# A change to a kernel

A Trainium2 kernel in raw Bass for eight cores. Each change is traced through the code before it is run; then its result is given, and at the end why.

## The inputs

The reference program's inputs, by name, type and shape, before any split over the cores:

~~~text
x: float32 [32, 512, 512]
cond_1024: float32 [32, 512]
mask_BxS_bk0: bool [32, 512]
L0_cond_ada_w: float32 [512, 1536]
L0_cond_ada_b: float32 [1536]
L0_cond_ssm_w1: float32 [512, 512]
L0_cond_ssm_b1: float32 [512]
L0_cond_ssm_w2: float32 [512, 512]
L0_cond_ssm_b2: float32 [512]
L0_cond_bwd_w1: float32 [512, 512]
L0_cond_bwd_b1: float32 [512]
L0_cond_bwd_w2: float32 [512, 512]
L0_cond_bwd_b2: float32 [512]
L0_cond_ffada_w: float32 [512, 1536]
L0_cond_ffada_b: float32 [1536]
L0_cond_ff_w1: float32 [512, 1024]
L0_cond_ff_b1: float32 [1024]
L0_cond_ff_w2: float32 [1024, 512]
L0_cond_ff_b2: float32 [512]
~~~

## The kernel

This version passes the check below. Parts that the changes do not touch are left out, as marked.

~~~python
from contextlib import ExitStack
import concourse.bass as bass
from concourse import mybir
F32 = mybir.dt.float32
BF16 = mybir.dt.bfloat16
F32R = mybir.dt.float32r
U32 = mybir.dt.uint32
I32 = mybir.dt.int32
ALU = mybir.AluOpType
ACT = mybir.ActivationFunctionType
AX = mybir.AxisListType
CORES = 8
P = 128
EPS = 1e-6
DMA = 16
CAP = 288
def build(nc, x, cond, mask, ada_w, ada_b, ssm_w1, ssm_b1, ssm_w2, ssm_b2, bwd_w1, bwd_b1, bwd_w2, bwd_b2,
          ffada_w, ffada_b, ff_w1, ff_b1, ff_w2, ff_b2, out):
    B, S, D = x.shape
    T = B * S
    C = T // P
    K = D // P
    J = 4
    W = J * P
    N = C // J
    LAST = N - 1
    PER = P // B
    HID = ff_w1.shape[1]
    M = HID // P
    HALF = M // 2
    G = 3
    SLOTS = G * P
    GROUP = [min(P, CAP - P * g) for g in range(G)]
    RING = 3
# ... lines 35 to 38 left out
    assert HID == 2 * D and K == HALF == J and C == N * J and P % B == 0 and B * K == P and SLOTS - P < CAP <= SLOTS <= W
    ctx = ExitStack()
    with ctx:
        def sb(name, shape, dt=F32):
            return ctx.enter_context(nc.sbuf_tensor(name, shape, dt))
        def sem(name):
# ... lines 45 to 51 stand in the diff
        whole = sb("whole", [P, 2, W])
        xhat = sb("xhat", [P, J, D])
        x_sb = sb("x_sb", [P, 2 * J, D])
        raw = sb("raw", [P, 4, J, D])
        table_a, table_b = sb("table_a", [P, 4, D]), sb("table_b", [P, 4, D])
        scale_a, shift_a, gate_a, b2_a = [table_a[:, i, :] for i in range(4)]
        scale_b, shift_b, gate_b, gate_b2 = [table_b[:, i, :] for i in range(4)]
        with nc.sbuf_tensor("finding", [P, 4 * W], F32) as finding:
# ... lines 60 to 66 stand in the diff
        finder = finding[0:J, 3 * SLOTS:3 * SLOTS + P]
        upto_slot = finding[:, 0:SLOTS].rearrange("p (g i) -> p g i", g=G)[:, :, 0:P - 1]
        diff = finding[:, 3 * SLOTS + P:3 * SLOTS + 2 * P]
        halves = finding[:, 3 * SLOTS + 2 * P:3 * SLOTS + 2 * P + 3 * P // 2].bitcast(BF16)
        upto, before, ones = halves[:, 0:P], halves[:, P:2 * P], halves[:, 2 * P:3 * P]
# ... lines 72 to 78 stand in the diff
        mask_bf, mask_f = sb("mask_bf", [P, C], BF16), sb("mask_f", [P, C])
        totals = sb("totals", [J, P], BF16)
        col_total, edges, col_no = sb("col_total", [J, 1]), sb("edges", [J, 2]), sb("col_no", [J, 1])
        tallies = sb("tallies", [P, 2], BF16)
        slot_of, place = sb("slot_of", [P, G]), sb("place", [P, G])
        tok_no = sb("tok_no", [P, G], U32)
        unmasked = sb("unmasked", [P, J])
        over_no = sb("over_no", [P, J], U32)
        last_count, other_count = sb("last_count", [1, 1]), sb("other_count", [1, 1])
# ... lines 88 to 93 stand in the diff
        ps_x = [ctx.enter_context(nc.psum_tensor(f"ps_x{i}", [P, 512], F32)) for i in range(2)]
        norm_d = nc.dram_tensor("norm_rows", [P * J, D], F32).ap()
        ssm_d = nc.dram_tensor("ssm_rows", [CAP, D], F32).ap()
        mid_d = nc.dram_tensor("mid_rows", [T, D], F32).ap()
        x_cols = x.rearrange("b s d -> (b s) d").rearrange("(p c) d -> p c d", c=C)
        mid_cols = mid_d.rearrange("(p c) d -> p c d", c=C)
# ... lines 100 to 106 stand in the diff
        third_in = [sem(f"third_in{i}") for i in range(4)]
        ssm_in = [sem(f"ssm_in{i}") for i in range(4)]
        xa_in, norm_stored = sem("xa_in"), sem("norm_stored")
# ... lines 110 to 117 stand in the diff
            sem("first_done"), sem("table_b_set"), sem("mods_done"), sem("tables_ready"), sem("gate_b2_ready"),
            sem("b2_summed"))
        w1_hi_ready, w1_lo_ready, w2_hi_ready, w2_lo_ready = (
            sem("w1_hi_ready"), sem("w1_lo_ready"), sem("w2_hi_ready"), sem("w2_lo_ready"))
        ring_hi_ready, ring_lo_ready, ring_used = sem("ring_hi_ready"), sem("ring_lo_ready"), sem("ring_used")
        dve_step, waited = sem("dve_step"), sem("waited")
        mask_ready, totals_ps, totals_ready, ranks_ps, col_hot_ready, found_ps, tok_ready = (
            sem("mask_ready"), sem("totals_ps"), sem("totals_ready"), sem("ranks_ps"), sem("col_hot_ready"),
            sem("found_ps"), sem("tok_ready"))
        counts_ready, over_ready, over_zeroed, over_gated = (
            sem("counts_ready"), sem("over_ready"), sem("over_zeroed"), sem("over_gated"))
# ... lines 129 to 134 stand in the diff
                self.stats_done = sem(f"{tag}_stats_done")
                self.mean_done = sem(f"{tag}_mean_done")
                self.var_ready = sem(f"{tag}_var_ready")
                self.rstd_ready = sem(f"{tag}_rstd_ready")
                self.scaled = sem(f"{tag}_scaled")
                self.xhat_ready = sem(f"{tag}_xhat_ready")
                self.x_turned = sem(f"{tag}_x_turned")
                self.y_hi_ready = sem(f"{tag}_y_hi_ready")
                self.y_lo_ready = sem(f"{tag}_y_lo_ready")
                self.h_summed = sem(f"{tag}_h_summed")
                self.h_hi_ready = sem(f"{tag}_h_hi_ready")
                self.h_lo_ready = sem(f"{tag}_h_lo_ready")
                self.o_summed = sem(f"{tag}_o_summed")
                self.biased = sem(f"{tag}_biased")
                self.gated = sem(f"{tag}_gated")
                self.out_ready = sem(f"{tag}_out_ready")
        a, b, g_ = Pipe("a"), Pipe("b"), Pipe("g")
        block = ctx.enter_context(nc.Block())
        last_halves = [(ps_o[J - 1][:, 0:D // 2], slice(0, D // 2)), (ps_x[0][:, 0:D // 2], slice(D // 2, D))]
# ... lines 154 to 159 stand in the diff
            eng.wait_ge(counts_ready, 1)
            return eng.value_load(counts[0:1, 0:1], min_val=0, max_val=T * T)
        def to_all(vec):
            return vec.rearrange("(o d) -> o d", o=1).to_broadcast([P, vec.shape[0]])
        def to_rows(vec):
            return vec.rearrange("(o d) -> o d", o=1).to_broadcast([B, vec.shape[0]])
        def third(w, c):
            return w.rearrange("(k p) (c n) -> c p k n", p=P, c=3)[c]
# ... lines 168 to 175 left out
        def ring_raw(i):
            part = [3, 0, 1, 2][i // HALF]
            if i < M:
                return raw[:, part, :, P * (i % HALF):P * (i % HALF) + P]
            return raw[:, part, i % HALF, :]
        xa, xc, over, ssm_rows = raw[:, 2, :, :], raw[:, 2, 0:G, :], raw[:, 3, :, :], raw[:, 0, 0:G, :]
        thirds = [x_tile(1), xhat[:, :, :], raw[:, 0, :, :], raw[:, 1, :, :]]
        tables = [gate_b, scale_a, shift_a, gate_a]
        third_banks = [ps_o[0], ps_o[1], ps_x[0], ps_x[1]]
        @block.sync
# ... lines 186 to 204 stand in the diff
            def load_x(t):
                sp.dma_start(x_tile(t), x_cols[:, J * t:J * t + J, :]).then_inc(x_in[t - 1], DMA)
            sp.wait_ge(zeroed, 2)
            for to, vec in ((gate_b, ffada_b[2 * D:3 * D]), (scale_a, ada_b[D:2 * D]), (shift_a, ada_b[0:D]),
                            (gate_a, ada_b[2 * D:3 * D])):
                sp.dma_start(to[0:B, :], to_rows(vec)).then_inc(rows_in, DMA)
            def load_third(i, w, c):
                sp.dma_start(thirds[i], third(w, c)).then_inc(third_in[i], DMA)
            load_third(0, ffada_w, 2)
            sp.wait_ge(b.x_turned, K)
            load_third(1, ada_w, 1)
            sp.wait_ge(w1_lo_ready, HALF)
            load_third(2, ada_w, 0)
            sp.wait_ge(w1_lo_ready, M)
            load_third(3, ada_w, 2)
            sp.dma_start(b2_a, to_all(ssm_b2)).then_inc(b2_in, DMA)
            sp.dma_start(gate_b2, to_all(bwd_b2)).then_inc(b2_in, DMA)
            sp.wait_ge(w2_lo_ready, HALF)
# ... lines 223 to 235 stand in the diff
            def store_out(t):
                sp.wait_ge(b.out_ready, J * t + J)
                sp.dma_start(out_cols[:, J * t:J * t + J, :], x_tile(t)).then_inc(out_stored[t], DMA)
# ... lines 239 to 241 left out
            sp.wait_ge(a.x_turned, K)
            sp.dma_start(raw[:, 2, :, :], w2_rows(bwd_w2)).then_inc(ssm_in[3], DMA)
# ... lines 244 to 251 left out
            for j in range(J - 1):
                sp.wait_ge(b.out_ready, J * LAST + j + 1)
                sp.dma_start(out_cols[:, J * LAST + j, :], x_tile(LAST)[:, j, :]).then_inc(out_stored[LAST], DMA)
            for i, (_, part) in enumerate(last_halves):
                sp.wait_ge(b.out_ready, C + i)
                sp.dma_start(out_cols[:, C - 1, part], x_tile(LAST)[:, J - 1, part]).then_inc(out_stored[LAST], DMA)
            sp.wait_ge(out_stored[2], DMA)
            sp.wait_ge(out_stored[LAST], DMA * (J - 1 + len(last_halves)))
            with sp.If(masked > CAP):
                sp.sem_inc(again, 1)
                for r, (first, second) in enumerate((((ssm_w1, bwd_w1), (ssm_w2, bwd_w2)),
# ... lines 263 to 266 left out
                    for i, w in enumerate((*first, *second)):
                        if r:
                            sp.wait_ge(again_lo, 2 * M)
                        sp.dma_start(raw[:, i, :, :], w1_columns(w) if i < 2 else w2_rows(w)).then_inc(again_raw, DMA)
                    for t in range(N):
# ... lines 272 to 274 left out
                        of = mid_cols if r else x_cols
                        sp.dma_start(x_tile(0), of[:, J * t:J * t + J, :]).then_inc(again_in, DMA)
                        sp.wait_ge(g_.out_ready, J * s + J)
                        to = out_cols if r else mid_cols
                        sp.dma_start(to[:, J * t:J * t + J, :], x_tile(0)).then_inc(again_stored, DMA)
                sp.wait_ge(again_stored, DMA * 2 * N)
        @block.gpsimd
        def _(pool):
            def count_up(to, pattern, base, per_partition):
                nc.gpsimd.iota(to, pattern=pattern, base=base, channel_multiplier=per_partition,
                               allow_small_or_imprecise_dtypes=True).then_inc(consts_set, 1)
            nc.gpsimd.memset(ident, 0.0).then_inc(zeros_set, 1)
            nc.gpsimd.memset(minus_half[:, :], -0.5).then_inc(consts_set, 1)
            pool.wait_ge(zeros_set, 1)
            nc.gpsimd.affine_select(out=ident, in_=ident, compare_op=ALU.not_equal, fill=1.0, base=0,
                                    pattern=[[-1, P]], channel_multiplier=1).then_inc(ident_ready, 1)
            count_up(diff, [[1, P]], 0, -1)
# ... lines 292 to 297 stand in the diff
                for i, (first, end) in enumerate(((0, J - 1), (J - 1, J))):
                    pool.wait_ge(pipe.var_ready, 2 * t + i + 1)
                    nc.gpsimd.tensor_tensor(out=rstd[:, first:end], in0=var_eps[:, first:end],
                                            in1=minus_half[:, first:end], op=ALU.pow).then_inc(pipe.rstd_ready, 1)
            power(b, 0)
            for m in range(M):
                pool.wait_ge(w1_hi_ready, m + 1)
                nc.gpsimd.tensor_tensor(w1_cut(w1_lo, m), raw_w1(m), w1_cut(w1_hi, m).bitcast(F32), ALU.subtract
                                        ).then_inc(w1_lo_ready, 1)
# ... lines 307 to 311 left out
            nc.gpsimd.tensor_tensor(b2_a, b2_a, gate_b2, ALU.add).then_inc(b2_summed, 1)
# ... lines 313 to 322 left out
            for i in range(2 * M):
                pool.wait_ge(ring_hi_ready, i + 1)
                if i < M:
                    to, cut = ring_w1(ring_lo, i), ring_w1(ring_hi, i)
                else:
                    to, cut = ring_lo[:, i % RING, :], ring_hi[:, i % RING, :]
                nc.gpsimd.tensor_tensor(to, ring_raw(i), cut.bitcast(F32), ALU.subtract).then_inc(ring_lo_ready, 1)
# ... lines 330 to 332 left out
            wait_alone(pool, over_ready, 1)
            wait_alone(pool, rows_stored, G * DMA)
# ... lines 335 to 345 left out
        def _(act):
            act.dma_start(cond_sb, cond).then_inc(cond_in, DMA)
            act.wait_ge(cond_in, DMA)
            nc.scalar.activation(silu_sb, cond_sb, ACT.Silu).then_inc(silu_done, 1)
            with nc.allow_non_contiguous_dma(reason="rows of 512 bytes"):
# ... lines 351 to 359 stand in the diff
            def cut(to, of):
                return nc.scalar.activation(to, of, ACT.Copy)
            def cut_w1(m):
                cut(w1_cut(w1_hi, m), raw_w1(m)).then_inc(w1_hi_ready, 1)
            def cut_w2(m):
                act.wait_ge(w2_in[m // HALF], DMA)
                cut(w2_hi[:, m, :], raw_w2(m)).then_inc(w2_hi_ready, 1)
            def cut_input(pipe, t, banks=(0, 1, 0, 1), of=ps_x, width=W):
                for k in range(K):
                    act.wait_ge(pipe.x_turned, K * t + k + 1)
                    cut(y_hi[:, k, 0:width], of[banks[k]][:, 0:width]).then_inc(pipe.y_hi_ready, 1)
            def cut_hidden(pipe, s, b1, func, width=W, between=lambda m: None):
                for m in range(M):
                    act.wait_ge(pipe.h_summed, M * s + m + 1)
                    if m >= 2:
                        act.wait_ge(pipe.h_lo_ready, M * s + m - 1)
                    summed = ps_h[m % 2][:, 0:width]
                    nc.scalar.activation(whole[:, m % 2, 0:width], summed, func, bias=b1[:, m:m + 1])
                    nc.scalar.activation(h_hi[:, m, 0:width], summed, func, bias=b1[:, m:m + 1]
# ... lines 379 to 397 stand in the diff
                    if i < HALF:
                        act.wait_ge(w1_in[2], DMA)
                        cut_w1(HALF + i)
# ... lines 401 to 403 left out
            for i in range(4):
                act.wait_ge(mods_done, i + 1)
                if tables[i] is scale_a:
                    last = nc.scalar.activation(tables[i], third_banks[i][:, :], ACT.Identity, bias=one[:, 0:1])
                else:
                    last = cut(tables[i], third_banks[i][:, :])
                last.then_inc(tables_ready, 1)
# ... lines 411 to 441 left out
            with act.If(masked > CAP):
                act.wait_ge(again, 1)
                for r in range(2):
# ... lines 445 to 447 left out
                    for m in range(M):
                        cut(w1_cut(w1_hi, m), raw_w1(m)).then_inc(again_hi, 1)
                    for m in range(M):
                        cut(w2_hi[:, m, :], raw_w2(m)).then_inc(again_hi, 1)
# ... lines 452 to 456 left out
        def _(dve):
            steps = [0]
            def link(ins):
# ... lines 460 to 466 stand in the diff
                def variance(first, end):
                    dve.wait_ge(pipe.mean_done, J * t + end)
                    nc.vector.tensor_scalar(var_eps[:, first:end], mean_var[:, first:end, 1], EPS, None, ALU.add
                                            ).then_inc(pipe.var_ready, 1)
                for j in range(J + 1):
                    if j < J:
                        if arrived:
                            dve.wait_ge(arrived[j], DMA)
                        nc.vector.bn_stats(stats[:, j, :], tokens[:, j, :]).then_inc(pipe.stats_done, 1)
                    if j:
                        dve.wait_ge(pipe.stats_done, J * t + j)
                        nc.vector.bn_aggr(mean_var[:, j - 1, :], stats[:, j - 1, :]).then_inc(pipe.mean_done, 1)
                    if j == J - 1:
                        variance(0, j)
                    if j == J:
                        variance(j - 1, j)
            def scale(pipe, t, tokens, to, by):
                dve.wait_ge(pipe.mean_done, J * t + J)
                for j in range(J):
                    nc.vector.scalar_tensor_tensor(out=to[:, j, :], in0=tokens[:, j, :], scalar=mean_var[:, j, 0:1],
                                                   in1=by, op0=ALU.subtract, op1=ALU.mult).then_inc(pipe.scaled, 1)
# ... lines 488 to 493 left out
            def low_input(pipe, t, banks=(0, 1, 0, 1), of=ps_x, width=W):
                for k in range(K):
                    dve.wait_ge(pipe.y_hi_ready, K * t + k + 1)
                    nc.vector.tensor_tensor(y_lo[:, k, 0:width], of[banks[k]][:, 0:width],
                                            y_hi[:, k, 0:width].bitcast(F32), ALU.subtract
                                            ).then_inc(pipe.y_lo_ready, 1)
# ... lines 500 to 526 left out
            def find_3():
# ... lines 528 to 533 left out
                nc.vector.scalar_tensor_tensor(out=col_hot, in0=slot_no, scalar=edges[:, 0:1], in1=in_col,
                                               op0=ALU.is_ge, op1=ALU.mult).then_inc(col_hot_ready, 1)
                nc.vector.tensor_tensor(over_no[:, :], ps_h[1][:, 3 * P:3 * P + J], unmasked[:, :], ALU.add
                                        ).then_inc(over_ready, 1)
            def find_4():
                dve.wait_ge(found_ps, 1)
                found = ps_x[0][:, 0:SLOTS].rearrange("p (g i) -> p g i", g=G)
                slots = slot_of[:, :].rearrange("p (g o) -> p g o", o=1)
                link(nc.vector.tensor_tensor(upto_slot, found[:, :, 0:P - 1], slots.to_broadcast([P, G, P - 1]),
                                             ALU.is_le))
                link(nc.vector.tensor_reduce(place[:, :], upto_slot, AX.X, ALU.add))
                nc.vector.scalar_tensor_tensor(out=tok_no[:, :], in0=place[:, :], scalar=float(J),
                                               in1=found[:, :, P - 1], op0=ALU.mult, op1=ALU.add
                                               ).then_inc(tok_ready, 1)
            find_1()
            dve.wait_ge(cond_turned, 1)
# ... lines 550 to 592 stand in the diff
                                        ).then_inc(b.biased, 1)
            def gate_sub(t, j, summed, part=slice(0, D)):
                nc.vector.tensor_tensor(summed, summed, gate_b[:, part], ALU.mult).then_inc(b.gated, 1)
            def add_sub(t, j, summed, part=slice(0, D), more=0):
                dve.wait_ge(b.gated, J * t + j + 1 + more)
                to = x_tile(t)[:, j, part]
                nc.vector.tensor_tensor(to, summed, to, ALU.add).then_inc(b.out_ready, 1)
            def gate_tile(t):
                dve.wait_ge(b.biased, t + 1)
                dve.wait_ge(b.o_summed, t + 1)
                for j in range(J):
                    gate_sub(t, j, ps_o[j][:, :])
                for j in range(J):
                    add_sub(t, j, ps_o[j][:, :])
            low_hidden(b, 0, between_0)
# ... lines 608 to 620 stand in the diff
            measure(a, 0, xa)
            dve.wait_ge(tables_ready, 4)
            scale(a, 0, xa, xa, scale_a)
            dve.wait_ge(ff_b2_in, DMA)
            nc.vector.tensor_tensor(gate_b2, gate_b2, gate_b, ALU.mult).then_inc(gate_b2_ready, 1)
            dve.wait_ge(gate_b2_ready, 1)
            based(0)
            low_input(b, 1)
# ... lines 629 to 637 left out
            dve.wait_ge(b.biased, 2)
# ... lines 639 to 693 left out
            with dve.If(masked > CAP):
                dve.wait_ge(again, 1)
                for r in range(2):
# ... lines 697 to 704 left out
                    for t in range(N):
# ... lines 706 to 714 left out
                        for j in range(J):
                            if r:
                                nc.vector.tensor_tensor(ps_o[j][:, :], ps_o[j][:, :], gate_b, ALU.mult
                                                        ).then_inc(g_.biased, 1)
                                dve.wait_ge(g_.biased, J * s + j + 1)
# ... lines 720 to 724 left out
                            else:
                                nc.vector.tensor_tensor(ps_o[j][:, :], ps_o[j][:, :], b2_a, ALU.add
                                                        ).then_inc(g_.biased, 1)
                                dve.wait_ge(g_.biased, J * s + j + 1)
                                nc.vector.tensor_tensor(ps_o[j][:, :], ps_o[j][:, :], gate_a, ALU.mult
                                                        ).then_inc(g_.gated, 1)
                                dve.wait_ge(g_.gated, J * s + j + 1)
                                nc.vector.scalar_tensor_tensor(
                                    out=tokens[:, j, :], in0=ps_o[j][:, :], scalar=mask_f[:, J * t + j:J * t + j + 1],
                                    in1=tokens[:, j, :], op0=ALU.mult, op1=ALU.add).then_inc(g_.out_ready, 1)
                dve.wait_ge(again_in, DMA)
        @block.tensor
# ... lines 737 to 743 stand in the diff
            for k in range(K):
                last = nc.tensor.transpose(ps_h[0][:, B * k:B * k + B], silu_sb[:, P * k:P * k + P], ident[0:B, 0:B])
            last.then_inc(cond_turned, 1)
            column = mask_bf[:, C - J:C]
# ... lines 748 to 790 stand in the diff
                if k >= 2:
                    pe.wait_ge(pipe.y_lo_ready, K * t + k - 1)
                for j in range(J):
                    last = nc.tensor.transpose(ps_x[k % 2][:, P * j:P * j + P], xhat[:, j, P * k:P * k + P], ident)
                last.then_inc(pipe.x_turned, 1)
            def turn_slots(k):
                if k >= 2:
                    pe.wait_ge(a.y_lo_ready, k - 1)
                for g in range(G):
                    n = GROUP[g]
                    if k == 0:
                        pe.wait_ge(xc_in[g], DMA)
# ... lines 803 to 824 stand in the diff
                nc.tensor.matmul(to, hi, w2_lo[:, m, part], start=False, stop=False)
                return nc.tensor.matmul(to, lo, w2_hi[:, m, part], start=False, stop=(m == M - 1))
            def layer2(pipe, s, turn, turn_after=TURN_AFTER):
                for m in range(M):
                    if pipe is b and s == 0:
                        pe.wait_ge(w2_lo_ready, m + 1)
                    pe.wait_ge(pipe.h_lo_ready, M * s + m + 1)
                    for j in range(J):
                        last = add_products(j, m, ps_o[j][:, :])
                    if m == M - 1:
# ... lines 835 to 853 stand in the diff
            pe.wait_ge(tok_ready, 1)
            later_strips(2)
            later_table(0)
# ... lines 857 to 869 left out
            for m in range(M):
                if m >= 2:
                    pe.wait_ge(a.h_hi_ready, m - 1)
                pe.wait_ge(ring_lo_ready, m + 1)
                cut_hi, cut_lo = ring_w1(ring_hi, m), ring_w1(ring_lo, m)
                for k in range(K):
                    if m == 0:
                        pe.wait_ge(a.y_lo_ready, k + 1)
                    to, hi, lo = ps_h[m % 2][:, 0:CAP], y_hi[:, k, 0:CAP], y_lo[:, k, 0:CAP]
                    nc.tensor.matmul(to, cut_hi[:, k, :], hi, start=(k == 0), stop=False)
                    nc.tensor.matmul(to, cut_hi[:, k, :], lo, start=False, stop=False)
                    last = nc.tensor.matmul(to, cut_lo[:, k, :], hi, start=False, stop=(k == K - 1))
                last.then_inc(a.h_summed, 1)
            pe.wait_ge(b.out_ready, J + G)
            for m in range(M):
                pe.wait_ge(ring_lo_ready, M + m + 1)
                pe.wait_ge(a.h_lo_ready, m + 1)
                cut_hi, cut_lo = ring_hi[:, (M + m) % RING, :], ring_lo[:, (M + m) % RING, :]
                for g in range(G):
                    n = GROUP[g]
                    hi, lo, to = h_hi[:, m, P * g:P * g + n], h_lo[:, m, P * g:P * g + n], ps_o[g][0:n, :]
                    nc.tensor.matmul(to, hi, cut_hi, start=(m == 0), stop=False)
                    nc.tensor.matmul(to, hi, cut_lo, start=False, stop=False)
                    last = nc.tensor.matmul(to, lo, cut_hi, start=False, stop=(m == M - 1))
# ... lines 894 to 901 left out
            for j in range(J - 1):
                for m in range(M):
                    if j == 0:
                        pe.wait_ge(b.h_lo_ready, M * LAST + m + 1)
                    last = add_products(j, m, ps_o[j][:, :])
                last.then_inc(b.o_summed, 1)
            for bank, part in last_halves:
                for m in range(M):
                    last = add_products(J - 1, m, bank, part)
# ... lines 911 to 926 left out
def kernel(**inputs):
# ... lines 928 to 931 left out
    rows, length, features = x.shape
# ... lines 933 to 947 left out
    for core in range(CORES):
# ... lines 949 to 951 left out
~~~

## The check

Each version is built for the chip and then run in the instruction-level simulator with its race detector on. The run must end, and the outputs must be finite and agree with the reference within bounds. A version can fail by a data race, a semaphore race, a deadlock, NaN or inf, wrong values, a read of memory that it has not written, or a refusal by the build. The simulator fills memory that was never written with NaN and refuses most reads of bytes that still belong to an earlier tile.

## Change 1, to the kernel above

~~~diff
--- before.py
+++ after.py
@@ -45,7 +45,7 @@
             return ctx.enter_context(nc.semaphore(name))
         w1_hi, w1_lo = sb("w1_hi", [P, K, HID], F32R), sb("w1_lo", [P, K, HID], F32R)
         w2_hi, w2_lo = sb("w2_hi", [P, M, D], F32R), sb("w2_lo", [P, M, D], F32R)
-        with nc.sbuf_tensor("early", [P, 2 * K * D + P], F32) as first:
+        with nc.sbuf_tensor("early", [P, 2 * K * D + 2 * D + P], F32) as first:
             pass
         h_hi, h_lo = sb("h_hi", [P, M, W], F32R), sb("h_lo", [P, M, W], F32R)
         y_hi, y_lo = sb("y_hi", [P, K, W], F32R), sb("y_lo", [P, K, W], F32R)
@@ -60,7 +60,8 @@
             pass
         ring_hi, ring_lo = sb("ring_hi", [P, RING, D], F32R), sb("ring_lo", [P, RING, D], F32R)
         early = first[:, 0:2 * K * D].rearrange("p (i k n) -> p i k n", i=2, k=K)
-        biases = first[0:2 * M, 2 * K * D:2 * K * D + P]
+        bias_rows = first[0:1, 2 * K * D:2 * K * D + 2 * D]
+        biases = first[0:2 * M, 2 * K * D + 2 * D:2 * K * D + 2 * D + P]
         slot_no = finding[0:J, 0:SLOTS]
         in_col = finding[0:J, SLOTS:2 * SLOTS]
         col_hot = finding[0:J, 2 * SLOTS:3 * SLOTS]
@@ -72,7 +73,7 @@
         cond_sb, silu_sb = whole[0:B, 0, :], whole[0:B, 1, :]
         siluT, spread = sb("siluT", [P, K, B]), sb("spread", [P, P])
         ident = sb("ident", [P, P])[:, :]
-        one = sb("one", [P, 1])
+        one, ones_row = sb("one", [P, 1]), sb("ones_row", [1, B])
         b1_all = sb("b1_all", [P, 2 * M])
         b1_b, b1_a = b1_all[:, 0:M], b1_all[:, M:2 * M]
         mask_u8 = sb("mask_u8", [P, C], mask.dtype)
@@ -88,6 +89,7 @@
         counts = sb("counts", [1, 1], I32)
         spare = sb("spare", [P, 1])
         stats, mean_var = sb("stats", [P, J, 6]), sb("mean_var", [P, J, 2])
+        minus_mean = sb("minus_mean", [P, J])
         var_eps, minus_half, rstd = sb("var_eps", [P, J]), sb("minus_half", [P, J]), sb("rstd", [P, J])
         ps_o = [ctx.enter_context(nc.psum_tensor(f"ps_o{j}", [P, 512], F32)) for j in range(J)]
         ps_h = [ctx.enter_context(nc.psum_tensor(f"ps_h{i}", [P, 512], F32)) for i in range(2)]
@@ -100,7 +102,7 @@
         out_cols = out.rearrange("b s d -> (b s) d").rearrange("(p c) d -> p c d", c=C)
         mask_in, cond_in, first_rows_in, rows_in, b1_in, b2_in, ff_b2_in = (
             sem("mask_in"), sem("cond_in"), sem("first_rows_in"), sem("rows_in"), sem("b1_in"), sem("b2_in"), sem("ff_b2_in"))
-        x0_in = [sem(f"x0_in{i}") for i in range(2)]
+        x0_in = [sem(f"x0_in{j}") for j in range(J)]
         x_in = [sem(f"x_in{t}") for t in range(1, N)]
         early_in = [sem(f"early_in{i}") for i in range(4)]
         w1_in, w2_in = [sem(f"w1_in{i}") for i in range(3)], [sem(f"w2_in{i}") for i in range(2)]
@@ -110,8 +112,8 @@
         xc_in = [sem(f"xc_in{g}") for g in range(G)]
         rows_stored, over_in = sem("rows_stored"), [sem(f"over_in{j}") for j in range(J)]
         out_stored = [sem(f"out_stored{t}") for t in range(N)]
-        consts_set, zeros_set, ident_ready, first_zeroed, zeroed = (
-            sem("consts_set"), sem("zeros_set"), sem("ident_ready"), sem("first_zeroed"), sem("zeroed"))
+        consts_set, zeros_set, ident_ready, ones_ready, zeroed = (
+            sem("consts_set"), sem("zeros_set"), sem("ident_ready"), sem("ones_ready"), sem("zeroed"))
         silu_done, cond_turned, siluT_ready, b1_turned, b1_ready = (
             sem("silu_done"), sem("cond_turned"), sem("siluT_ready"), sem("b1_turned"), sem("b1_ready"))
         first_done, table_b_set, mods_done, tables_ready, gate_b2_ready, b2_summed = (
@@ -129,6 +131,8 @@
         again, again_raw, again_hi, again_lo, again_in, again_stored = (
             sem("again"), sem("again_raw"), sem("again_hi"), sem("again_lo"), sem("again_in"), sem("again_stored"))
         centred, x3_fixed = sem("centred"), sem("x3_fixed")
+        plus_one, means_ready, first_parts, first_ready = (
+            sem("plus_one"), sem("means_ready"), sem("first_parts"), sem("first_ready"))
         spread_ready, parts_done, parts_ready = sem("spread_ready"), sem("parts_done"), sem("parts_ready")
         class Pipe:
             def __init__(self, tag):
@@ -154,6 +158,8 @@
         def wait_alone(eng, semaphore, value):
             eng.wait_ge(semaphore, value)
             eng.sem_inc(waited, 1)
+        def half(i):
+            return slice(D // 2 * i, D // 2 * i + D // 2)
         def x_tile(t):
             return x_sb[:, J * (t % 2):J * (t % 2) + J, :]
         def outside(eng):
@@ -186,19 +192,19 @@
         def _(sp):
             sp.dma_start(mask_u8[:, :], mask.rearrange("b s -> (b s)").rearrange("(p c) -> p c", c=C)
                          ).then_inc(mask_in, DMA)
-            for i in range(2):
-                sp.dma_start(x_sb[:, 2 * i:2 * i + 2, :], x_cols[:, 2 * i:2 * i + 2, :]).then_inc(x0_in[i], DMA)
-            for i in range(4):
-                c, k = (1, 0)[i // 2], K // 2 * (i % 2)
-                sp.dma_start(early[:, i // 2, k:k + K // 2, :], third(ffada_w, c)[:, k:k + K // 2, :]
-                             ).then_inc(early_in[i], DMA)
+            sp.dma_start(bias_rows[0:1, :], ffada_b[0:2 * D].rearrange("(o d) -> o d", o=1)).then_inc(first_rows_in, DMA)
+            for j in range(J):
+                sp.dma_start(x_sb[:, j, :], x_cols[:, j, :]).then_inc(x0_in[j], DMA)
             def w1_columns(w):
                 return w.rearrange("(k p) n -> p k n", p=P)
             def w2_rows(w):
                 return w.rearrange("(m p) n -> p m n", p=P)
-            for i in range(2):
-                sp.dma_start(raw[:, 0, :, 2 * P * i:2 * P * i + 2 * P],
-                             w1_columns(ff_w1[:, 2 * P * i:2 * P * i + 2 * P])).then_inc(w1_in[i], DMA)
+            def load_early(h):
+                for i, c in enumerate((1, 0)):
+                    sp.dma_start(early[:, i, :, half(h)], third(ffada_w, c)[:, :, half(h)]).then_inc(early_in[2 * h + i], DMA)
+            for h in range(2):
+                load_early(h)
+                sp.dma_start(raw[:, 0, :, half(h)], w1_columns(ff_w1[:, half(h)])).then_inc(w1_in[h], DMA)
             sp.dma_start(raw[:, 1, :, :], w1_columns(ff_w1[:, D:HID])).then_inc(w1_in[2], DMA)
             sp.dma_start(raw[:, 2, :, :], w2_rows(ff_w2[0:D, :])).then_inc(w2_in[0], DMA)
             sp.dma_start(raw[:, 3, :, :], w2_rows(ff_w2[D:HID, :])).then_inc(w2_in[1], DMA)
@@ -223,13 +229,13 @@
             sp.dma_start(xa, x_cols[:, J * LAST:J * LAST + J, :]).then_inc(xa_in, DMA)
             sp.wait_ge(w2_lo_ready, M)
             sp.dma_start(raw[:, 3, :, :], w1_columns(ssm_w1)).then_inc(ssm_in[0], DMA)
-            sp.wait_ge(parts_done, 3)
+            sp.wait_ge(parts_done, 1)
             load_x(1)
             sp.wait_ge(b2_summed, 1)
             sp.dma_start(gate_b2, to_all(ff_b2)).then_inc(ff_b2_in, DMA)
-            sp.wait_ge(parts_done, 5)
+            sp.wait_ge(parts_done, 3)
             sp.dma_start(raw[:, 0, :, :], w1_columns(bwd_w1)).then_inc(ssm_in[1], DMA)
-            sp.wait_ge(parts_done, 6)
+            sp.wait_ge(parts_done, 4)
             sp.dma_start(raw[:, 1, :, :], w2_rows(ssm_w2)).then_inc(ssm_in[2], DMA)
             sp.wait_ge(a.xhat_ready, J)
             sp.dma_start(norm_d.rearrange("(p j) d -> p j d", j=J), xa).then_inc(norm_stored, DMA)
@@ -292,6 +298,9 @@
             count_up(slot_no, [[1, SLOTS]], 0, 0)
             count_up(col_no[:, :], [[0, 1]], 0, 1)
             count_up(slot_of[:, :], [[P, G]], 0, 1)
+            pool.wait_ge(first_rows_in, DMA)
+            nc.gpsimd.tensor_scalar(bias_rows[0:1, D:2 * D], bias_rows[0:1, D:2 * D], 1.0, None, ALU.add
+                                    ).then_inc(plus_one, 1)
             nc.gpsimd.memset(table_a[:, 0:3, :], 0.0).then_inc(zeroed, 1)
             nc.gpsimd.memset(gate_b, 0.0).then_inc(zeroed, 1)
             def power(pipe, t):
@@ -351,9 +360,6 @@
                 act.dma_start(biases[0:M, :], ff_b1.rearrange("(m p) -> m p", p=P)).then_inc(b1_in, DMA)
                 act.dma_start(biases[M:M + HALF, :], ssm_b1.rearrange("(m p) -> m p", p=P)).then_inc(b1_in, DMA)
                 act.dma_start(biases[M + HALF:2 * M, :], bwd_b1.rearrange("(m p) -> m p", p=P)).then_inc(b1_in, DMA)
-            act.wait_ge(first_zeroed, 1)
-            act.dma_start(scale_b[0:B, :], to_rows(ffada_b[D:2 * D])).then_inc(first_rows_in, DMA)
-            act.dma_start(shift_b[0:B, :], to_rows(ffada_b[0:D])).then_inc(first_rows_in, DMA)
             def load_table(func):
                 act.wait_ge(consts_set, 1)
                 nc.scalar.activation(spare[:, :], minus_half[:, 0:1], func)
@@ -379,19 +385,49 @@
                                          ).then_inc(pipe.h_hi_ready, 1)
                     between(m)
             load_table(ACT.Gelu_apprx_tanh)
+            act.wait_ge(ident_ready, 1)
+            for k in range(K):
+                rows = slice(B * k, B * k + B)
+                cut(spread[rows, :].rearrange("p (b q) -> p b q", q=PER),
+                    ident[rows, rows].rearrange("p (b o) -> p b o", o=1).to_broadcast([B, B, PER])
+                    ).then_inc(spread_ready, 1)
+            def copy_parts(n):
+                i, h = n % 2, n // 2
+                act.wait_ge(first_parts, n + 1)
+                cut(whole[:, i, half(h)], ps_x[i][:, half(h)]).then_inc(first_ready, 1)
+            def centre(j):
+                nc.scalar.activation(xhat[:, j, :], x_tile(0)[:, j, :], ACT.Identity, bias=minus_mean[:, j:j + 1]
+                                     ).then_inc(centred, 1)
+            def turned_high(k):
+                act.wait_ge(b.x_turned, k + 1)
+                cut(y_hi[:, k, :], ps_o[k][:, :]).then_inc(b.y_hi_ready, 1)
+            copy_parts(0)
+            act.wait_ge(means_ready, 1)
+            centre(0)
+            centre(1)
+            copy_parts(1)
+            centre(2)
+            centre(3)
             act.wait_ge(w1_in[0], DMA)
             cut_w1(0)
             cut_w1(1)
-            for k in range(K):
-                act.wait_ge(b.x_turned, k + 1)
-                cut(y_hi[:, k, :], ps_o[k][:, :]).then_inc(b.y_hi_ready, 1)
+            copy_parts(2)
+            act.wait_ge(b.scaled, J)
+            cut(scale_b[:, half(0)], ps_h[0][:, half(0)]).then_inc(table_b_set, 1)
+            turned_high(0)
+            act.wait_ge(b.xhat_ready, 2)
+            cut(shift_b[:, half(0)], ps_h[1][:, half(0)]).then_inc(table_b_set, 1)
+            turned_high(1)
+            copy_parts(3)
+            act.wait_ge(b.scaled, 2 * J)
+            cut(scale_b[:, half(1)], ps_x[0][:, half(0)]).then_inc(table_b_set, 1)
+            turned_high(2)
+            turned_high(3)
+            act.wait_ge(b.xhat_ready, K)
+            cut(shift_b[:, half(1)], ps_x[1][:, half(0)]).then_inc(table_b_set, 1)
             act.wait_ge(w1_in[1], DMA)
             cut_w1(2)
             cut_w1(3)
-            act.wait_ge(b.scaled, J)
-            nc.scalar.activation(scale_b, ps_x[0][:, :], ACT.Identity, bias=one[:, 0:1]).then_inc(table_b_set, 1)
-            act.wait_ge(b.xhat_ready, J)
-            cut(shift_b, ps_x[1][:, :]).then_inc(table_b_set, 1)
             act.wait_ge(b1_ready, 1)
             def cut_weights(m):
                 for i in (2 * m, 2 * m + 1):
@@ -460,7 +496,7 @@
                 steps[0] += 1
                 ins.then_inc(dve_step, 1)
                 dve.wait_ge(dve_step, steps[0])
-            nc.vector.memset(table_b[:, 0:2, :], 0.0).then_inc(first_zeroed, 1)
+            nc.vector.memset(ones_row[:, :], 1.0).then_inc(ones_ready, 1)
             nc.vector.memset(one[:, :], 1.0)
             nc.vector.memset(ones, 1.0)
             def measure(pipe, t, tokens, arrived=None):
@@ -550,43 +586,43 @@
             nc.vector.tensor_copy(siluT[:, :, :], ps_h[0][:, 0:K * B].rearrange("p (k b) -> p k b", k=K)
                                   ).then_inc(siluT_ready, 1)
             find_2()
-            dve.wait_ge(ident_ready, 1)
-            for k in range(K):
-                rows = slice(B * k, B * k + B)
-                nc.vector.tensor_copy(
-                    spread[rows, :].rearrange("p (b q) -> p b q", q=PER),
-                    ident[rows, rows].rearrange("p (b o) -> p b o", o=1).to_broadcast([B, B, PER])
-                ).then_inc(spread_ready, 1)
-            measure(b, 0, x_tile(0), [x0_in[j // 2] for j in range(J)])
+            measure(b, 0, x_tile(0), x0_in)
+            dve.wait_ge(b.mean_done, J)
+            nc.vector.tensor_scalar(minus_mean[:, :], mean_var[:, :, 0], -1.0, None, ALU.mult).then_inc(means_ready, 1)
             find_3()
-            for j in range(J):
-                dve.wait_ge(b.rstd_ready, 1 + (j == J - 1))
-                nc.vector.tensor_scalar(xhat[:, j, :], x_tile(0)[:, j, :], mean_var[:, j, 0:1], rstd[:, j:j + 1],
-                                        ALU.subtract, ALU.mult).then_inc(centred, 1)
+            dve.wait_ge(b1_turned, 1)
+            nc.vector.tensor_copy(b1_all[:, :], ps_o[3][:, 0:2 * M]).then_inc(b1_ready, 1)
             def add_parts(i, bank, rows):
                 nc.vector.tensor_tensor(whole[:, i % 2, :], bank[:, :], rows, ALU.add).then_inc(parts_ready, 1)
-            dve.wait_ge(first_rows_in, 2 * DMA)
-            dve.wait_ge(parts_done, 1)
-            add_parts(0, ps_x[0], scale_b)
-            dve.wait_ge(b1_turned, 1)
-            nc.vector.tensor_copy(b1_all[:, :], ps_h[1][:, 0:2 * M]).then_inc(b1_ready, 1)
-            dve.wait_ge(first_done, 1)
-            for j in range(J):
-                dve.wait_ge(centred, j + 1)
-                nc.vector.scalar_tensor_tensor(out=xhat[:, j, :], in0=ps_x[0][:, :], scalar=1.0, in1=xhat[:, j, :],
-                                               op0=ALU.add, op1=ALU.mult).then_inc(b.scaled, 1)
-            dve.wait_ge(parts_done, 2)
-            add_parts(1, ps_x[1], shift_b)
-            dve.wait_ge(b.scaled, J)
-            for k in range(K):
-                dve.wait_ge(first_done, 2 if k == 0 else 3)
-                part = xhat[:, :, P * k:P * k + P]
-                shift = (ps_h[1][:, 0:P] if k == 0 else ps_x[1][:, P * k:P * k + P])
-                nc.vector.tensor_tensor(part, part, shift.rearrange("p (o n) -> p o n", o=1).to_broadcast([P, J, P]),
-                                        ALU.add).then_inc(b.xhat_ready, 1)
-            low_input(b, 0, range(K), ps_o)
+            def scale_half(h, by):
+                dve.wait_ge(first_done, 2 * h + 1)
+                for j in range(J):
+                    dve.wait_ge(centred, j + 1)
+                    dve.wait_ge(b.rstd_ready, 1 + (j == J - 1))
+                    part = xhat[:, j, half(h)]
+                    nc.vector.scalar_tensor_tensor(out=part, in0=part, scalar=rstd[:, j:j + 1], in1=by, op0=ALU.mult,
+                                                   op1=ALU.mult).then_inc(b.scaled, 1)
+            def shift_half(h, plus):
+                dve.wait_ge(first_done, 2 * h + 2)
+                dve.wait_ge(b.scaled, J * h + J)
+                for i in range(K // 2):
+                    part = xhat[:, :, half(h)][:, :, P * i:P * i + P]
+                    row = plus[:, P * i:P * i + P].rearrange("p (o n) -> p o n", o=1)
+                    nc.vector.tensor_tensor(part, part, row.to_broadcast([P, J, P]), ALU.add).then_inc(b.xhat_ready, 1)
+            def turned_low(k):
+                dve.wait_ge(b.y_hi_ready, k + 1)
+                nc.vector.tensor_tensor(y_lo[:, k, :], ps_o[k][:, :], y_hi[:, k, :].bitcast(F32), ALU.subtract
+                                        ).then_inc(b.y_lo_ready, 1)
+            scale_half(0, ps_h[0][:, half(0)])
+            shift_half(0, ps_h[1][:, half(0)])
+            turned_low(0)
+            scale_half(1, ps_x[0][:, half(0)])
+            turned_low(1)
+            shift_half(1, ps_x[1][:, half(0)])
+            turned_low(2)
+            turned_low(3)
             def between_0(m):
-                if m == 1:
+                if m == 2:
                     find_4()
             def based(t):
                 nc.vector.tensor_tensor(x_tile(t), x_tile(t), table_b[:, 3:4, :].to_broadcast([P, J, D]), ALU.add
@@ -608,13 +644,13 @@
             dve.wait_ge(rows_in, 4 * DMA)
             dve.wait_ge(b.h_lo_ready, M)
             for i in range(4):
-                dve.wait_ge(parts_done, 3 + i)
+                dve.wait_ge(parts_done, 1 + i)
                 if i >= 2:
                     dve.wait_ge(mods_done, i - 1)
                 add_parts(i, third_banks[i], tables[i])
             dve.wait_ge(x_in[0], DMA)
             measure(b, 1, x_tile(1))
-            dve.wait_ge(table_b_set, 2)
+            dve.wait_ge(table_b_set, 4)
             scale(b, 1, x_tile(1), xhat, scale_b)
             normal(b, 1, xhat, shift_b)
             dve.wait_ge(xa_in, DMA)
@@ -737,7 +773,7 @@
         def _(pe):
             def idle_matmuls(n):
                 for _ in range(n):
-                    nc.tensor.matmul(ps_h[0][:, 0:P], ident, ident, start=True, stop=True)
+                    nc.tensor.matmul(ps_o[2][:, 0:P], ident, ident, start=True, stop=True)
             pe.wait_ge(ident_ready, 1)
             idle_matmuls(4)
             pe.wait_ge(silu_done, 1)
@@ -748,43 +784,54 @@
             pe.wait_ge(mask_ready, 4)
             nc.tensor.matmul(ps_h[1][:, P:P + 2], ones, tallies[:, :], start=True, stop=True)
             nc.tensor.matmul(ps_h[1][0:J, 0:P], column, ones, start=True, stop=True).then_inc(totals_ps, 1)
-            pe.wait_ge(siluT_ready, 1)
             pe.wait_ge(counts_ready, 1)
             nc.tensor.matmul(ps_h[1][0:J, 2 * P:3 * P], column, upto, start=True, stop=False)
             nc.tensor.matmul(ps_h[1][0:J, 2 * P:3 * P], before[0:J, 0:J], totals[:, :], start=False, stop=True)
             nc.tensor.matmul(ps_h[1][:, 3 * P:3 * P + J], before, column, start=True, stop=False)
             nc.tensor.matmul(ps_h[1][:, 3 * P:3 * P + J], totals[:, :], before[0:J, 0:J], start=False, stop=True
                              ).then_inc(ranks_ps, 1)
-            idle_matmuls(10)
-            def strips(to, of, arrived):
+            pe.wait_ge(b1_in, 3 * DMA)
+            nc.tensor.transpose(ps_o[3][:, 0:2 * M], biases, ident[0:2 * M, 0:2 * M]).then_inc(b1_turned, 1)
+            idle_matmuls(4)
+            def strips(to, of, biased=None):
                 for k in range(K):
-                    if k % 2 == 0:
-                        pe.wait_ge(arrived[k // 2], DMA)
-                    last = nc.tensor.matmul(to[B * k:B * k + B, :], siluT[:, k, :], of[:, k, :], start=True, stop=True,
-                                            tile_position=(0, B * k))
-                last.then_inc(parts_done, 1)
+                    last = nc.tensor.matmul(to[B * k:B * k + B, :], siluT[:, k, :], of[:, k, :], start=(k != biased),
+                                            stop=True, tile_position=(0, B * k))
+                return last
             def spread_parts(i, to, part=slice(0, D)):
                 return nc.tensor.matmul(to, spread[:, :], whole[:, i % 2, part], start=True, stop=True)
-            strips(ps_x[0], early[:, 0, :, :], early_in[0:2])
-            pe.wait_ge(b1_in, 3 * DMA)
-            pe.wait_ge(over_ready, 1)
-            nc.tensor.transpose(ps_h[1][:, 0:2 * M], biases, ident[0:2 * M, 0:2 * M]).then_inc(b1_turned, 1)
-            pe.wait_ge(spread_ready, K)
-            pe.wait_ge(parts_ready, 1)
-            spread_parts(0, ps_x[0][:, :]).then_inc(first_done, 1)
-            idle_matmuls(2)
-            strips(ps_x[1], early[:, 1, :, :], early_in[2:4])
-            idle_matmuls(2)
-            pe.wait_ge(parts_ready, 2)
-            pe.wait_ge(b1_ready, 1)
-            spread_parts(1, ps_h[1][:, 0:P], slice(0, P)).then_inc(first_done, 1)
-            spread_parts(1, ps_x[1][:, :]).then_inc(first_done, 1)
-            for k in range(K):
+            def first_strips(n):
+                i, h = n % 2, n // 2
+                row = bias_rows[0:1, (D, 0)[i]:(D, 0)[i] + D]
+                nc.tensor.matmul(ps_x[i][B * i:B * i + B, half(h)], ones_row[0:1, :], row[:, half(h)], start=True,
+                                 stop=False, tile_position=(0, B * i))
+                pe.wait_ge(early_in[n], DMA)
+                strips(ps_x[i][:, half(h)], early[:, i, :, half(h)], i).then_inc(first_parts, 1)
+            def first_table(n, to):
+                pe.wait_ge(first_ready, n + 1)
+                spread_parts(n % 2, to, half(n // 2)).then_inc(first_done, 1)
+            def turn_first(k):
                 pe.wait_ge(b.xhat_ready, k + 1)
                 for j in range(J):
                     last = nc.tensor.transpose(ps_o[k][:, P * j:P * j + P], xhat[:, j, P * k:P * k + P], ident)
                 last.then_inc(b.x_turned, 1)
-                idle_matmuls(1)
+            pe.wait_ge(ones_ready, 1)
+            pe.wait_ge(plus_one, 1)
+            pe.wait_ge(siluT_ready, 1)
+            first_strips(0)
+            pe.wait_ge(spread_ready, K)
+            first_table(0, ps_h[0][:, half(0)])
+            first_strips(1)
+            idle_matmuls(2)
+            pe.wait_ge(over_ready, 1)
+            first_table(1, ps_h[1][:, half(0)])
+            idle_matmuls(3)
+            first_strips(2)
+            turn_first(0)
+            first_table(2, ps_x[0][:, half(0)])
+            turn_first(1)
+            first_strips(3)
+            first_table(3, ps_x[1][:, half(0)])
             def turn_chunk(pipe, t, k):
                 if k == 0:
                     pe.wait_ge(pipe.xhat_ready, J * t + J)
@@ -803,22 +850,42 @@
                     last = nc.tensor.transpose(ps_x[k % 2][:, P * g:P * g + n], xc[0:n, g, P * k:P * k + P],
                                                ident[0:n, 0:n])
                 last.then_inc(a.x_turned, 1)
-            def layer1(pipe, s, between=lambda m: None):
+            def input_products(m, k):
+                cut_hi, cut_lo = w1_hi[:, k, P * m:P * m + P], w1_lo[:, k, P * m:P * m + P]
+                to, hi, lo = ps_h[m % 2][:, :], y_hi[:, k, :], y_lo[:, k, :]
+                nc.tensor.matmul(to, cut_hi, hi, start=(k == 0), stop=False)
+                nc.tensor.matmul(to, cut_hi, lo, start=False, stop=False)
+                return nc.tensor.matmul(to, cut_lo, hi, start=False, stop=(k == K - 1))
+            def layer1(pipe, s):
                 for m in range(M):
                     if m >= 2:
                         pe.wait_ge(pipe.h_hi_ready, M * s + m - 1)
-                    if pipe is b and s == 0:
-                        pe.wait_ge(w1_lo_ready, m + 1)
                     for k in range(K):
                         if m == 0:
                             pe.wait_ge(pipe.y_lo_ready, K * s + k + 1)
-                        cut_hi, cut_lo = w1_hi[:, k, P * m:P * m + P], w1_lo[:, k, P * m:P * m + P]
-                        to, hi, lo = ps_h[m % 2][:, :], y_hi[:, k, :], y_lo[:, k, :]
-                        nc.tensor.matmul(to, cut_hi, hi, start=(k == 0), stop=False)
-                        nc.tensor.matmul(to, cut_hi, lo, start=False, stop=False)
-                        last = nc.tensor.matmul(to, cut_lo, hi, start=False, stop=(k == K - 1))
+                        last = input_products(m, k)
                     last.then_inc(pipe.h_summed, 1)
-                    between(m)
+            def layer1_first():
+                for h in range(2):
+                    for m in range(2):
+                        if h == 0:
+                            pe.wait_ge(w1_lo_ready, m + 1)
+                            pe.wait_ge(table_b_set, m + 1)
+                        for k in range(2 * h, 2 * h + 2):
+                            pe.wait_ge(b.y_lo_ready, k + 1)
+                            last = input_products(m, k)
+                        if h == 0:
+                            turn_first(2 + m)
+                        else:
+                            last.then_inc(b.h_summed, 1)
+                for m in range(2, M):
+                    pe.wait_ge(b.h_hi_ready, m - 1)
+                    pe.wait_ge(w1_lo_ready, m + 1)
+                    for k in range(K):
+                        last = input_products(m, k)
+                    last.then_inc(b.h_summed, 1)
+                    if m == 2:
+                        find_slots()
             def add_products(j, m, to, part=slice(0, D)):
                 hi, lo = h_hi[:, m, P * j:P * j + P], h_lo[:, m, P * j:P * j + P]
                 nc.tensor.matmul(to, hi, w2_hi[:, m, part], start=(m == 0), stop=False)
@@ -835,19 +902,19 @@
                         last.then_inc(pipe.o_summed, 1)
                     if m in turn_after:
                         turn(turn_after.index(m))
-            def find_slots(m):
-                if m == 1:
-                    pe.wait_ge(table_b_set, 2)
-                    pe.wait_ge(col_hot_ready, 1)
-                    for g in range(G):
-                        last = nc.tensor.matmul(ps_x[0][:, P * g:P * g + P], col_hot[:, P * g:P * g + P], finder,
-                                                start=True, stop=True)
-                    last.then_inc(found_ps, 1)
-            layer1(b, 0, find_slots)
+            def find_slots():
+                pe.wait_ge(table_b_set, 4)
+                pe.wait_ge(col_hot_ready, 1)
+                for g in range(G):
+                    last = nc.tensor.matmul(ps_x[0][:, P * g:P * g + P], col_hot[:, P * g:P * g + P], finder,
+                                            start=True, stop=True)
+                last.then_inc(found_ps, 1)
+            layer1_first()
             def later_strips(i):
-                strips(third_banks[i], thirds[i], (third_in[i], third_in[i]))
+                pe.wait_ge(third_in[i], DMA)
+                strips(third_banks[i], thirds[i]).then_inc(parts_done, 1)
             def later_table(i):
-                pe.wait_ge(parts_ready, 3 + i)
+                pe.wait_ge(parts_ready, 1 + i)
                 spread_parts(i, third_banks[i][:, :]).then_inc(mods_done, 1)
             later_strips(0)
             later_strips(1)
~~~

### Trace

1. Inventory, in diff order.
- `early` grows by 2*D floats; `bias_rows` is new and `biases` moves up.
- New `ones_row`, `minus_mean`; `x0_in` has J semaphores.
- `first_zeroed` becomes `ones_ready`; new `plus_one`, `means_ready`, `first_parts`, `first_ready`; new `half`.
- SP: bias row load, x by column, early weights by half, `parts_done` waits 3/5/6 become 1/3/4.
- Pool: adds 1 to the scale bias.
- ACT: bias DMAs removed; spread, part copies, centring, turned cuts and four `table_b_set`.
- DVE: table memset gone, `scale_half`/`shift_half`/`turned_low`, `b1` from `ps_o[3]`, `find_4` at m 2, renumbered parts.
- PE: idle work goes to `ps_o[2]`; `first_strips`, `first_table`, `turn_first`, `layer1_first`, moved `find_slots`.

2. Sizes. `B * K == P` and K = J = 4 give B = 32, PER = 4; the bank width W = 512 matches D = 512, so M = 8. `early` is now 5248 floats = 20992 B. The block frees it, and `h_hi` (16384 B) with the start of `h_lo` takes the same bytes. Can hidden writes hit live bias data? They follow `h_summed`, incremented by PE after all `first_strips` and the `biases` transpose; TensorE matmuls complete in program order. That alias closes. Beyond it, the new tensors' own sizes are only 128 + 16 B per partition.

3. Bias route. SP loads `bias_rows[0:1, :]`; Pool waits `first_rows_in` 16, adds 1.0 to columns D:2D, raises `plus_one`; PE waits for it and `ones_ready`. For n=0, i=0 takes row D:2D (scale), n=1 takes 0:D (shift). The K=1 matmul writes quadrant i with `start=True`, then `strips` uses `start=(k != biased)`, so only quadrant i accumulates. Does a start in quadrant 0 erase quadrant 1's bits when i=1? The Trainium skill's PSUM page limits the clear to the quadrants written, so no. Operands start at partition 0, matching row position 0. Spread sums the four quadrants, so the bias enters once.

4. First PE/ACT handshakes. n=0: `first_parts` 1, ACT copies `ps_x[0]` half 0 into `whole[:, 0, half(0)]`, `first_ready` 1, PE spreads into `ps_h[0]`, `first_done` 1. The old `cond_sb`/`silu_sb` bytes in `whole` are free because PE passed `silu_done` and transposed `silu_sb` before `first_parts`. `ps_h[0]` is free through `siluT_ready`; `ps_h[1]` through `over_ready`. n=2 writes `ps_x[0]` half 1 after `first_ready` 1; its spread to half 0 waits `first_ready` 3. n=3 treats `ps_x[1]` likewise. No overlap in a bank.

5. DVE/ACT on table banks. DVE reads `ps_h[0]` in `scale_half(0)`; ACT waits `b.scaled` J = 4 before cutting it. `ps_h[1]` waits `xhat_ready` 2. `ps_x[0]` waits `b.scaled` 8, `ps_x[1]` waits `xhat_ready` 4. PE overwrites `ps_h[0]`, `ps_h[1]` after `table_b_set` 1 and 2. These readers are separated. Each DVE operation has one PSUM tensor.

6. Could the interleave deadlock? PE `turn_first(0)` needs `xhat_ready` 1, which needs `first_done` 2, already issued. `turn_first(1)` sits behind `first_table(2)`, needing ACT `copy_parts(2)`, which precedes `turned_high(0)`. ACT `copy_parts(3)` follows `turned_high(1)` and needs `first_strips(3)`, which follows `turn_first(1)`. DVE `turned_low(1)` then needs `y_hi_ready` 2, satisfied. PE `layer1_first` h=0 needs `y_lo_ready` 1 and 2, then `turn_first(2)` needs `xhat_ready` 3 from `first_done` 4. The remaining turns follow. No cycle.

7. Layer 1 split: k=0,1 into `ps_h[0]`, a transpose into `ps_o[2]`, k=0,1 into `ps_h[1]`, a transpose into `ps_o[3]`, then k=2,3 with `start=False`. The transposes use other banks, so the bits survive. `ps_o[3]` held b1, read by DVE long before `xhat_ready` 4 on its in-order queue. `find_slots` waits `table_b_set` 4, so `ps_x[0]` is free.

8. Totals of reused semaphores. `parts_done` ends at 4, `parts_ready` at 4, `table_b_set` at 4: the printed waits match. `b.x_turned`, `b.y_hi_ready`, `b.y_lo_ready` and `b.xhat_ready` each end tile 0 at 4, as K*t and J*t require. `b.scaled` differs: `scale_half` runs twice, each with J increments of `b.scaled`, so tile 0 leaves 8 instead of 4.

9. Who counts on `b.scaled` later? Tile 1 runs `scale(b, 1, x_tile(1), xhat, scale_b)`, whose four instructions increment `pipe.scaled`, and then `normal(b, 1, xhat, shift_b)`, which must read `xhat` on the same engine. The body of `normal` is in the left-out lines 488 to 493. What can its threshold be? In the passing code the semaphore held 4 + 4 = 8 after `scale(b, 1, ...)`, so any satisfiable wait there is at most 8. It now holds 8 before `scale(b, 1, ...)` issues its first instruction. Any such wait is already met. For tile 2 the old total is 12, and 12 is already reached before its scale begins.

10. Does something else order the pair? `rstd_ready` comes from Pool through `var_ready`, raised in `measure`, before `scale`. `mean_done` is also earlier. The printed waits between are absent. The VectorE page of the Trainium skill says the DRAIN does not make a same-engine read-after-write safe; the code itself waits on `b.scaled` before `shift_half`, and `link` exists for the same reason. The writes by `scale` to `xhat[:, j, :]` and the reads and rewrites by `normal` are left unordered. The only reservation is that the wait in `normal` is not printed, yet `pipe.scaled` has no other printed generic consumer.

11. Weighing. Handshakes of tile 0 hold, as does the alias of `early`. The doubled `b.scaled` count leaves tile 1's wait stale on every schedule, which should be reported as a data race on `xhat` before any output is compared. The forecast is a data race, with the unseen wait line as the remaining doubt.

Verdict before the run: it fails with a data race (chance of passing: 14 in 100).

### Result

The version failed with a data race.

~~~text
RaceCondition: Single-core race (core 0)
READ(xhat) without proper synchronization with prior op WRITE(xhat) which is DVE instruction #77, but this READ is only synchronized with DVE instructions through #75.
Prior Instruction I-1188 : DVE TensorScalarPtr wait:S[b_mean_done]>=8 out=[dt.float32@xhat_set:[[2048, 128], [1, 512]]] in=[dt.float32@x_sb_set+2048:[[4096, 128], [1, 512]], dt.float32@mean_var_set:[[8, 128], [1, 1]], dt.float32@table_b_set:[[2048, 128], [1, 512]]] op0=AluOpType.subtract reverse0=False op1=AluOpType.mult reverse1=False apply_transpose=False is_tensor_scalar_addr=False is_scalar_tensor_tensor=True is_tensor_tensor_scan=False negate_second_output=False  update:S[b_scaled]++1
Current Instruction I-1194 : DVE TensorScalarPtr wait:S[b_scaled]>=5 out=[dt.float32@xhat_set:[[2048, 128], [1, 512]]] in=[dt.float32@xhat_set:[[2048, 128], [1, 512]], dt.float32@rstd_set:[[4, 128], [1, 1]], dt.float32@table_b_set+512:[[2048, 128], [1, 512]]] op0=AluOpType.mult reverse0=False op1=AluOpType.add reverse1=False apply_transpose=False is_tensor_scalar_addr=False is_scalar_tensor_tensor=True is_tensor_tensor_scan=False negate_second_output=False  update:S[b_xhat_ready]++1
~~~

## Trying a fix

Step 9 found it: `S[b_scaled]>=5` was met by tile 0's 8 increments, so I-1194 reads `xhat` without waiting for I-1188. Tile 0 must leave 4. One half needs its own semaphore; the other keeps `b.scaled`, on which the tile 1 threshold still depends.

~~~diff
--- before.py
+++ after.py
@@ -131,5 +131,5 @@
         again, again_raw, again_hi, again_lo, again_in, again_stored = (
             sem("again"), sem("again_raw"), sem("again_hi"), sem("again_lo"), sem("again_in"), sem("again_stored"))
-        centred, x3_fixed = sem("centred"), sem("x3_fixed")
+        centred, x3_fixed, first_scaled = sem("centred"), sem("x3_fixed"), sem("first_scaled")
         plus_one, means_ready, first_parts, first_ready = (
             sem("plus_one"), sem("means_ready"), sem("first_parts"), sem("first_ready"))
@@ -413,5 +413,5 @@
             cut_w1(1)
             copy_parts(2)
-            act.wait_ge(b.scaled, J)
+            act.wait_ge(first_scaled, J)
             cut(scale_b[:, half(0)], ps_h[0][:, half(0)]).then_inc(table_b_set, 1)
             turned_high(0)
@@ -420,5 +420,5 @@
             turned_high(1)
             copy_parts(3)
-            act.wait_ge(b.scaled, 2 * J)
+            act.wait_ge(b.scaled, J)
             cut(scale_b[:, half(1)], ps_x[0][:, half(0)]).then_inc(table_b_set, 1)
             turned_high(2)
@@ -602,8 +602,8 @@
                     part = xhat[:, j, half(h)]
                     nc.vector.scalar_tensor_tensor(out=part, in0=part, scalar=rstd[:, j:j + 1], in1=by, op0=ALU.mult,
-                                                   op1=ALU.mult).then_inc(b.scaled, 1)
+                                                   op1=ALU.mult).then_inc((first_scaled, b.scaled)[h], 1)
             def shift_half(h, plus):
                 dve.wait_ge(first_done, 2 * h + 2)
-                dve.wait_ge(b.scaled, J * h + J)
+                dve.wait_ge((first_scaled, b.scaled)[h], J)
                 for i in range(K // 2):
                     part = xhat[:, :, half(h)][:, :, P * i:P * i + P]
~~~

Half 0 now counts 4 on the new semaphore and half 1 counts 4 on `b.scaled`, so tile 1's wait for 5 needs its own first scaled column again. Both ACT cuts and both `shift_half` waits follow the same split, so no order in tile 0 is lost. The patch costs one semaphore and no memory. A second fault may lie later in tile 1 or in left-out lines, though the other printed totals match. Chance of passing: 84 in 100.

The patched version passed the check.

The pass confirms that the split count cures the fault: tile 1's threshold again depends on tile 1's own `scale`. The two ACT waits and the two `shift_half` waits keep the order of tile 0. The ACT hunks were not tested alone, and the patched version was not run on a chip.

## Why change 1 failed

The rule behind the message: a DVE read of bytes that an earlier DVE instruction wrote needs a wait that covers that write, or an explicit drain between the two. Before the change tile 0 left J = 4, so the threshold inside `normal` could be met only by tile 1's own `scale`.

Chip harm is unclear. The VectorE page of the Trainium skill denies that DRAIN makes a same-engine read-after-write safe, but says that one intervening DVE op removed the measured staleness. Here the other three `scale` columns stand between the pair.

The trace in hindsight. The forecast was right. Step 8 found the doubled count, and step 9 showed that every threshold usable in the passing code is already met. Steps 9 and 10 rested on the left-out body of `normal`; the message shows its wait and names the `xhat` pair. The result also supports the handshakes of tile 0 in steps 4 to 7 for the simulator only: the patched version leaves them unchanged except for the split semaphore. Step 10's cited page does not by itself settle harm on a chip, because three DVE operations lie between this writer and reader.

To carry over. When a change alters how often one tile increments a cumulative semaphore, for example by splitting its work into more instructions, recount that tile's total and test every later tile's threshold against it, including waits inside shared helpers.
